# A change to a kernel

A Trainium2 kernel in raw Bass. Each change is traced through the code before it is run; then its result is given, and at the end why.

## The inputs

From the reference program:

~~~python
kernel_name = 'mk_gnn_resnorm_d4_gnn_r32_1283e8'
~~~

The reference program's inputs, by name, type and shape:

~~~text
x: float32 [50000, 128]
src: int32 [25000]
dst: int32 [25000]
edge_attr_16: float32 [25000, 16]
edge_type_8: int32 [25000]
edge_weight: float32 [25000]
edge_weight1: float32 [25000, 1]
L0_gnn_Wl0: float32 [128, 128]
L0_gnn_bl0: float32 [128]
L0_gnn_Wr0: float32 [128, 128]
L0_gnn_Wl1: float32 [128, 128]
L0_gnn_bl1: float32 [128]
L0_gnn_Wr1: float32 [128, 128]
L0_gnn_Wl2: float32 [128, 128]
L0_gnn_bl2: float32 [128]
L0_gnn_Wr2: float32 [128, 128]
L1_gnn_bond_W: float32 [16, 128]
L1_gnn_bond_b: float32 [128]
L1_gnn_eps: float32 [1]
L1_gnn_W1: float32 [128, 256]
L1_gnn_b1: float32 [256]
L1_gnn_W2: float32 [256, 128]
L1_gnn_b2: float32 [128]
L2_gnn_t: float32 [128]
L2_gnn_W1: float32 [128, 128]
L2_gnn_b1: float32 [128]
L2_gnn_g1: float32 [128]
L2_gnn_be1: float32 [128]
L2_gnn_W2: float32 [128, 128]
L2_gnn_b2: float32 [128]
L2_gnn_g2: float32 [128]
L2_gnn_be2: float32 [128]
L2_gnn_Wt: float32 [128, 128]
L2_gnn_bt: float32 [128]
L3_gnn_W1: float32 [8, 128, 128]
L3_gnn_loop_w1: float32 [128, 128]
L3_gnn_b1: float32 [128]
L3_gnn_W2: float32 [8, 128, 128]
L3_gnn_loop_w2: float32 [128, 128]
L3_gnn_b2: float32 [128]
~~~

## The kernel

This version passes the check below. Parts that the changes do not touch are left out, as marked.

~~~python
from contextlib import ExitStack
import concourse.bass as bass
from concourse import mybir
F32 = mybir.dt.float32
F16 = mybir.dt.float16
I32 = mybir.dt.int32
U16 = mybir.dt.uint16
ALU = mybir.AluOpType
ACT = mybir.ActivationFunctionType
AX = mybir.AxisListType
P = 128
N, E, D = 50000, 25000, 128
TILES = -(-E // P)
LAST = E - (TILES - 1) * P
BATCH = 7
BATCHES = TILES // BATCH
RING = 4
HALF = 512
PAIR = 2 * HALF
ROWS = HALF // P
LW = 2
WORD = 1 << 16
NPAIR = -(-N // PAIR)
NHALF = 2 * NPAIR
BLOCKS = PAIR // P
TOP = N - PAIR
EVERY = 3
GROUP = 2
# ... lines 29 to 34 stand in the diff
TURNS = BATCHES // RING
EPS = 1e-5
assert TILES % BATCH == 0 and BATCHES % RING == 0 and TILES % 2 == 0
SAGE, GIN, GCN, RGCN = "sage", "gin", "gcn", "rgcn"
class Round:
    def __init__(self, kind, layer, source, out, res=None, relu=False, norm=False):
        self.kind, self.layer, self.source, self.out = kind, layer, source, out
        self.res, self.relu, self.norm = res, relu, norm
class Counted:
    def __init__(self, semaphore, base):
        self.semaphore, self.base = semaphore, base
class StepSemaphores:
    PAIRS = ("loaded", "put", "feature_stored", "residual", "scaled_stored", "dinv_loaded")
    NAMES = ("taken", "high", "low", "every", "out", "feature", "rows", "rows_copied", "turned", "turn_copied", "agg",
             "bn", "var", "std", "rstd", "moved", "normed", "copied", "turned_edges", "masked_done", "masked_used",
             "hidden_made", "hidden_done", "scaled", "emb_done", "emb_used", "gelu_done", "weighed_edges",
             "gain_step", "gained", "bn2", "var2", "std2", "rstd2", "moved2", "normed2", "sum_made")
    def __init__(self, shared, totals, part, rel):
        def one(name, total, used=True):
            at = Counted(shared[name], totals[name])
            totals[name] += total * used
            return at
        def pair(name, total, used=True):
            return [one(f"{name}{a}", total, used) for a in range(2)]
        rows, last, gin, gcn, two = part == 0, part >= 2, part == 3, part >= 4, part == 5
        self.loaded, self.stored = pair("loaded", 16 * NPAIR), pair("put", 16 * NPAIR)
        self.batch_in = one("taken", 0 if rel else BATCHES + gin)
        self.hi_done = one("high", (1 + rel) * BATCHES)
        self.lo_done = one("low", (1 + rel) * BATCHES)
        self.every_ready = one("every", NHALF)
        self.out_done = one("out", NHALF)
        self.feature_done = one("feature", NHALF)
        self.rows_done = one("rows", NHALF)
        self.rows_copied = one("rows_copied", NHALF)
        self.turned = one("turned", NHALF, rows or two)
        self.turn_copied = one("turn_copied", NHALF, rows or two)
        self.agg_done = one("agg", NHALF, rows and not rel)
        self.feature_stored = pair("feature_stored", 16 * NPAIR, not last or two)
        self.scaled_stored = pair("scaled_stored", 16 * NPAIR, gin)
        self.scaled = one("scaled", NPAIR, gin or part == 4)
        self.dinv_loaded = pair("dinv_loaded", 16 * NPAIR, gcn)
        self.gain_step, self.gained = one("gain_step", NPAIR, gcn), one("gained", NPAIR, gcn)
        self.bn2, self.var2, self.std2 = one("bn2", NPAIR, two), one("var2", NPAIR, two), one("std2", NPAIR, two)
        self.rstd2, self.moved2, self.normed2 = one("rstd2", NPAIR, two), one("moved2", NPAIR, two), one("normed2", NPAIR, two)
        self.sum_made = one("sum_made", NHALF, two)
        self.hidden_made = one("hidden_made", 2 * NHALF, gin)
        self.hidden_done = one("hidden_done", 2 * NHALF, gin)
        self.emb_done = one("emb_done", 2 * BATCHES + 2, gin)
        self.emb_used = one("emb_used", 2 * BATCHES + 4, gin)
        self.gelu_done = one("gelu_done", BATCHES + 1, gin)
        self.weighed = one("weighed_edges", BATCHES + 1, gin)
        self.res_loaded = pair("residual", 16 * NPAIR, last and part != 4)
        self.bn_done = one("bn", NHALF, last)
        self.var_done = one("var", NPAIR, last)
        self.std_done = one("std", NPAIR, last)
        self.rstd_done = one("rstd", NPAIR, last)
        self.moved = one("moved", NPAIR, last)
        self.normed = one("normed", NPAIR, last)
        self.copied = one("copied", BATCHES + 1, rel)
        self.et_done = one("turned_edges", 2 * (BATCHES + 2), rel)
        self.masked_done = one("masked_done", REL * (2 * BATCHES + 1), rel)
        self.masked_used = one("masked_used", REL * (2 * BATCHES + 1), rel)
class RoundSemaphores:
    def __init__(self, weights_in, weights_before, oh_ready, oh_used):
        self.weights_in, self.weights_before = weights_in, weights_before
        self.oh_ready, self.oh_used = oh_ready, oh_used
ROUNDS = [
    Round(SAGE, 0, "x", "s1", relu=True),
# ... lines 103 to 113 left out
def build_gnn(nc, A, out_ap, rounds=ROUNDS):
    ctx = ExitStack()
    with ctx:
# ... lines 117 to 129 left out
        type_dram = nc.dram_tensor("type_scratch", (BATCHES, BATCH * P), F16, kind="Internal").ap()
        dinv_dram = nc.dram_tensor("dinv_scratch", (NHALF, HALF), F32, kind="Internal").ap()
        raw = sb("raw", [P, RING * BATCH, D])
        msg = sb("msg", [P, TILES, 2 * D], F16)
        edge_v = sb("edge_v", [P, BATCH, D])
        attr_now = sb("attr_now", [P, P])
        src_i = sb("src_i", [P, TILES], I32)
        dst_f = sb("dst_f", [P, TILES])
        ew = sb("ew", [P, TILES])
        ew1 = sb("ew1", [P, TILES])
        type_in = sb("type_in", [P, RING, BATCH * P], F16)
        ecol = sb("ecol", [P, TILES, 4], F16)
        onehot = sb("onehot", [P, 2 * EVERY + MORE * GROUP, HALF], F16)
# ... lines 143 to 161 left out
        inv_e = sb("inv_e", [P, TILES])
# ... lines 163 to 188 left out
        dst_i = flat(res_in[:, 0:2, :])[:, 0:TILES].bitcast(I32)
        etype_f = flat(o[:, 2:4, :])[:, 0:TILES]
        etype_i = flat(res_in[:, 2:4, :])[:, 0:TILES].bitcast(I32)
        dst_rows = res_in[0:HT, 4:6, :].bitcast(I32)
        before, diag = (edge_v[:, k, :] for k in range(2))
# ... lines 194 to 197 left out
        tile_no, odd_f = flat(v[:, 2:4, :])[:, 0:TILES], flat(v[:, 4:6, :])[:, 0:2 * NPAIR + 2]
# ... lines 199 to 205 left out
        earlier_m, later_m = (more_masked[0:HT, k, 0:2 * TILES].rearrange("p (q t) -> p q t", q=2) for k in range(2))
        run_wide = more_masked[0:HT, 2, :].rearrange("p (k e) -> p k e", e=P)
        equal = more_masked[0:HT, 3, 0:TILES]
        back_sb = more_masked[:, 3, TILES:2 * TILES]
        at_first, at_last = flat(o2[:, 0:2, :])[:, 0:TILES], flat(o2[:, 2:4, :])[:, 0:TILES]
# ... lines 211 to 221 left out
        type_rows = msg[0:HT, 0:2, 0:P]
# ... lines 223 to 235 left out
        first_b, last_b = p_wide[:, 0, 0:TILES], p_wide[:, 0, TILES:2 * TILES]
        in_tile, back_p = p_agg[:, 0, 0:TILES], p_agg[:, 1, 0:TILES]
        earlier_p, later_p = p_dense[:, 1, 0:TILES], p_edge[:, 0:TILES]
# ... lines 239 to 252 left out
        gathered = [sem(f"gathered{q}") for q in range(RING)]
# ... lines 254 to 289 left out
        S = [StepSemaphores(shared, totals, part_of(rd), rd.kind == RGCN) for rd in rounds]
        weights_in = sem("weights_in")
        weights_of = [16 * len(round_weights(rd)) if rd.kind != SAGE else 0 for rd in rounds]
        R = [RoundSemaphores(weights_in, sum(weights_of[:r]), sem(f"oh_ready{r}"), sem(f"oh_used{r}"))
             for r in range(len(rounds))]
# ... lines 295 to 300 left out
        def packed(entries, kind):
            return nc.values_load_multi_w_load_instructions(
                entries, engines=[kind], min_val=0, max_val=(1 << 31) - 1,
                skip_runtime_bounds_check_because="entries that the setup computes and clamps")[1]
        def group_of(eng, word):
            return eng.snap((word & (WORD - 1)).with_bounds(min_val=0, max_val=WORD - 1))
        def tile_in(eng, word):
            return eng.snap(((word >> 16) & 255).with_bounds(min_val=0, max_val=TILES - EVERY))
        def batch_in_word(eng, word):
            return eng.snap(((word >> 24) & 31).with_bounds(min_val=0, max_val=BATCHES))
        def tile_of(t0, i0, i, j):
            return (t0 + (i - i0) * GROUP + (EVERY + j)).with_bounds(min_val=0, max_val=TILES - 1)
        def ring_place(i, j):
            return ((i % MORE) * GROUP + (2 * EVERY + j)).with_bounds(
                min_val=2 * EVERY, max_val=2 * EVERY + MORE * GROUP - 1)
        def each_batch(eng, e0, e1, body):
            with eng.If(e0 < e1):
                with eng.Fori(e0, e1) as e:
                    body(e.with_bounds(min_val=0, max_val=BATCHES - 1))
        def wait_apart(eng, semaphore, value):
            if isinstance(semaphore, Counted):
                semaphore, value = semaphore.semaphore, value + semaphore.base
            eng.wait_ge(semaphore, value)
            eng.sem_inc(passed, 1)
# ... lines 325 to 339 left out
        def wait(eng, counted, value):
            if not isinstance(value, int) or value > 0:
                eng.wait_ge(counted.semaphore, value + counted.base)
# ... lines 343 to 353 left out
        def pair_list(eng, kind, row):
            first, second, third = packed(words[0:1, bass.ds(row, 3)], kind)
            i1 = group_of(eng, second)
            return ((tile_in(eng, first), group_of(eng, first), i1),
                    (tile_in(eng, second), i1, group_of(eng, third), tile_in(eng, third))), (first, second, third)
# ... lines 359 to 370 left out
        def early_batches(eng, kind, body):
            (word,) = packed(words[0:1, 2:3], kind)
            end = eng.snap(((word >> 24) & 31).with_bounds(min_val=1, max_val=BATCHES))
            if body:
                with eng.Fori(0, end) as e:
                    body(e.with_bounds(min_val=0, max_val=BATCHES - 1))
# ... lines 377 to 379 left out
        def _(sp):
# ... lines 381 to 385 left out
            sp.dma_start(dst_rows[0:HT - 1, 1, :],
                         flat_dst[HT * P:(TILES - 1) * P].rearrange("(p e) -> p e", e=P)).then_inc(edges_in, 16)
            sp.dma_start(dst_rows[HT - 1:HT, 1, 0:LAST],
                         flat_dst[(TILES - 1) * P:E].rearrange("(p e) -> p e", p=1)).then_inc(edges_in, 16)
# ... lines 390 to 396 left out
            def sage(r, rd, k):
# ... lines 398 to 467 left out
                def step(it):
# ... lines 469 to 494 left out
                    elif k == 1:
# ... lines 496 to 501 left out
                    elif k == 1:
# ... lines 503 to 529 left out
                    sage(r, rd, rd.layer)
                    continue
                sage(r, rd, part_of(rd))
            all_stored(sp, len(rounds) - 1)
        @block.gpsimd
        def _(pool):
            nc.gpsimd.iota(col_i[:, :], pattern=[[1, ROWS], [ROWS, P]], base=0, channel_multiplier=0).then_inc(iotas, 1)
            nc.gpsimd.iota(lane_i[:, :], pattern=[[1, 2 * P]], base=0, channel_multiplier=0).then_inc(iotas, 1)
            nc.gpsimd.iota(odd_i[:, :], pattern=[[2, NPAIR + 1], [4, 2]], base=-1, channel_multiplier=0).then_inc(iotas, 1)
            nc.gpsimd.iota(row_i[:, :], pattern=[[0, 1]], base=0, channel_multiplier=1).then_inc(iotas, 1)
            nc.gpsimd.iota(base_i[:, :], pattern=[[-PAIR, NPAIR], [HALF, 2]], base=TOP,
                           channel_multiplier=0).then_inc(iotas, 1)
            pool.wait_ge(edges_in, 16 * edge_loads)
            def gather_batch(r, src_d, e):
                for j in range(BATCH):
                    t = e * BATCH + j
                    nc.gpsimd.indirect_dma_start(
                        out=raw[:, (e % RING) * BATCH + j, :], out_offset=None, in_=src_d,
                        in_offset=bass.IndirectOffsetOnAxis(ap=src_i[:, t:t + 1], axis=0),
                    ).then_inc(gathered[e % RING], 16)
            def gin_edges(r, src_d):
                q = S[r]
                pool.dma_start(attr_now[0:BATCH * DE, :], A["edge_attr_16"][0:1, :, :].rearrange("o f e -> f (o e)")
                               ).then_inc(gathered[0], 16)
                all_stored(pool, r - 1)
                def attributes(e):
                    wait(pool, q.emb_done, 2 * e)
                    pool.dma_start(attr_now[0:BATCH * DE, :], A["edge_attr_16"][e:e + 1, :, :].rearrange("o f e -> f (o e)")
                                   ).then_inc(gathered[e % RING], 16)
                def gather(e):
                    if e >= RING:
                        wait(pool, q.emb_used, 2 * (e - RING + 1) + 2)
                    gather_batch(r, src_d, e)
                def hand_over(e):
                    if e < BATCHES:
                        pool.wait_ge(gathered[e % RING], 16 * (per_batch[r] * (e // RING + 1) + landed_before[r]))
                    pool.sem_inc(q.batch_in.semaphore, 1)
                def weigh(e):
                    wait(pool, q.gelu_done, e + 1)
                    at = min(e, BATCHES - 1) * BATCH
                    share = ew1[:, at:at + BATCH].unsqueeze(2).to_broadcast([P, BATCH, D])
                    nc.gpsimd.tensor_tensor(edge_v[:, :, :], edge_v[:, :, :], share, ALU.mult
                                            ).then_inc(q.weighed.semaphore, 1)
                gather(0)
                hand_over(0)
                gather(1)
                for e in range(BATCHES + 1):
                    weigh(e)
                    if e + 1 < BATCHES:
                        attributes(e + 1)
                    if e + 2 < BATCHES:
                        gather(e + 2)
                    if e < BATCHES:
                        hand_over(e + 1)
            def sage(r, src_d, rel, weight):
                q = S[r]
                if rel:
                    pool.wait_ge(types_stored, 16)
                def hand_over(e):
                    slot = e % RING
                    pool.wait_ge(gathered[slot], 16 * (per_batch[r] * (e // RING + 1) + landed_before[r]))
                    if rel:
                        wait(pool, q.et_done, 2 * e + 2)
                        nc.gpsimd.tensor_copy(edge_v[:, :, :], raw[:, slot * BATCH:(slot + 1) * BATCH, :]
                                              ).then_inc(q.copied.semaphore, 1)
                        return
                    if e == 0 and r == 0:
                        pool.wait_ge(inv_ready, 1)
# ... lines 598 to 603 stand in the diff
                    gather_batch(r, src_d, e)
                    if rel:
                        if e >= RING:
                            wait(pool, q.lo_done, 2 * (e - RING + 1))
                        pool.dma_start(type_in[:, e % RING, :], type_dram[e:e + 1, :].partition_broadcast(P)
                                       ).then_inc(gathered[e % RING], 16)
                    if e > 2:
# ... lines 611 to 617 stand in the diff
            for r, rd in enumerate(rounds):
                s = R[r]
                src_d = dram[rd.source]
                if rd.kind == GIN:
                    gin_edges(r, src_d)
                    continue
                if r:
                    all_stored(pool, r - 1)
                sage(r, src_d, int(rd.kind == RGCN), ew if rd.kind == GCN else inv_e)
        @block.scalar
        def _(act):
            PT = mybir.EngineType.Activation
            act.wait_ge(lists_in, 16)
            act.wait_ge(sage_weights_in, 16 * len(sage_weights))
            def sage(r, k, rel):
                q = S[r]
                def gelu(e):
                    wait_apart(act, q.emb_used, 2 * e + 4)
                    nc.scalar.activation(flat(edge_v[:, :, :]), flat(edge_v[:, :, :]), ACT.Gelu
                                         ).then_inc(q.gelu_done.semaphore, 1)
                def batch(e):
                    if k == 3:
                        wait_apart(act, q.weighed, e + 1)
                        nc.scalar.activation(msg[:, bass.ds(e * BATCH, BATCH), 0:D], edge_v[:, :, :], ACT.Copy
                                             ).then_inc(q.hi_done.semaphore, 1)
                        gelu(e + 1)
                        return
                    if not rel:
                        wait_apart(act, q.batch_in, e + 1)
                    if rel:
                        for part, (j0, j1) in enumerate(QUARTERS):
                            wait_apart(act, q.masked_used, e * (2 * REL) + (REL * (part + 2)))
                            nc.scalar.activation(
                                msg[:, bass.ds(e * BATCH + j0, j1 - j0), 0:D],
                                related[part][:, 0:(j1 - j0) * D].rearrange("p (j d) -> p j d", d=D), ACT.Copy
                                ).then_inc(q.hi_done.semaphore, 1)
                        return
                    nc.scalar.activation(msg[:, bass.ds(e * BATCH, BATCH), 0:D],
                                         raw[:, bass.ds((e % RING) * BATCH, BATCH), :], ACT.Copy).then_inc(q.hi_done.semaphore, 1)
                def batches(it):
                    if rel or k == 3:
                        if exists(it + 1):
                            each_batch(act, *batch_list(act, PT, it + 1), batch)
                        return
                    if is_zero(it):
                        each_batch(act, *batch_list(act, PT, 1), batch)
                    if exists(it + 2):
                        each_batch(act, *batch_list(act, PT, it + 2), batch)
                def turn_copy(it, a):
                    if not exists(it):
                        return
                    wait(act, q.turned, it * 2 + (a + 1))
                    wait(act, q.out_done, it * 2 + (a - 1))
                    nc.scalar.activation(h_t[:, a, :], p_tr[:, :], ACT.Copy).then_inc(q.turn_copied.semaphore, 1)
                def sums_out(it, a):
                    if not exists(it):
                        return
                    wait(act, q.out_done, it * 2 + (a + 1))
                    wait(act, q.hidden_made, it * 4 + (2 * a - 2))
                    nc.scalar.activation(agg_t[:, a, :], p_agg[:, a, :], ACT.Copy).then_inc(q.feature_done.semaphore, 1)
                def hidden(it, a):
                    if not exists(it):
                        return
                    wait(act, q.rows_done, it * 2 + (a - 1))
                    for m in range(2):
                        wait(act, q.hidden_made, it * 4 + (2 * a + m + 1))
                        nc.scalar.activation(hid[:, a, m, :], p_wide[:, m, :], ACT.Relu, bias=b1_col[:, m:m + 1]
                                             ).then_inc(q.hidden_done.semaphore, 1)
# ... lines 686 to 769 left out
                def step(it):
# ... lines 771 to 795 left out
                    elif k == 1:
# ... lines 797 to 800 left out
                    elif k == 3:
# ... lines 802 to 818 left out
                elif k == 3:
                    sums_out(0, 0)
                elif k < 3:
# ... lines 822 to 834 left out
        def _(pe):
# ... lines 836 to 861 left out
                nc.tensor.matmul(in_tile[:, q * HT:(q + 1) * HT], run[:, q * P:(q + 1) * P], ident[0:HT, 0:HT],
                                 start=q == 0, stop=True, skip_group_check=True)
            for k, (sums, which) in enumerate(((earlier_p, earlier_m), (later_p, later_m))):
                for q in range(2):
                    last = nc.tensor.matmul(sums, run_wide[:, 2 * k + q, :], which[:, q, :], start=q == 0, stop=q == 1)
            last.then_inc(pe_prep, 1)
            pe.wait_ge(prep_to_pe, 6)
            nc.tensor.matmul(in_tile, mirror, back_sb, start=False, stop=True, skip_group_check=True).then_inc(pe_prep, 1)
            pe.wait_ge(lists_in, 16)
            pe.wait_ge(sage_weights_in, 16 * len(sage_weights))
            def sage(r, k, rel):
                q, rounds_s = S[r], R[r]
                pe.sem_inc(rounds_s.oh_used, MORE)
                if k >= 3:
                    pe.wait_ge(constants, constants_of[k])
                if k == 3:
                    for b in range(ROWS):
                        last = nc.tensor.transpose(p_dense[0:NHALF, 0, b * P:(b + 1) * P],
                                                   dinv_blocks[:, b * NHALF:(b + 1) * NHALF], ident[:, :])
                    last.then_inc(dinv_turned, 1)
                    pe.wait_ge(dinv_copied, 1)
                    pe.sem_inc(q.emb_used.semaphore, 2)
                if rel:
                    pe.sem_inc(q.et_done.semaphore, 2)
                    pe.sem_inc(q.masked_used.semaphore, REL)
                into = p_dense if rel else p_wide
                def embed(e):
                    wait_apart(pe, q.batch_in, e + 1)
                    for part, (j0, j1) in enumerate(QUARTERS):
                        wait_apart(pe, q.emb_used, 2 * e + (part + 1))
                        nc.tensor.matmul(embedded[part][:, 0:(j1 - j0) * D], attr_now[0:BATCH * DE + 1, :],
                                         flat(bond[0:BATCH * DE + 1, j0:j1, :]), start=True, stop=True
                                         ).then_inc(q.emb_done.semaphore, 1)
                def batch(e):
                    if k == 3:
                        embed(e + 1)
                        return
                    for part in range(2):
                        wait_apart(pe, q.lo_done, e * 2 + (part - 1))
                        products(e, part)
                        turn_edges(e + 1, part)
                def turn_edges(e, part):
                    if part == 0:
                        wait_apart(pe, q.copied, e + 1)
                    j0, j1 = QUARTERS[part]
                    for j in range(j0, j1):
                        last = nc.tensor.transpose(p_wide[:, part, (j - j0) * P:(j - j0 + 1) * P],
                                                   edge_v[:, j, :], ident[:, :])
                    last.then_inc(q.et_done.semaphore, 1)
                def products(e, part):
                    j0, j1 = QUARTERS[part]
                    for m in range(REL):
                        wait(pe, q.masked_done, e * (2 * REL) + (part * REL + m + 1))
                        for j in range(j1 - j0):
                            last = nc.tensor.matmul(
                                related[part][:, j * D:(j + 1) * D], masked[m][:, j * P:(j + 1) * P],
                                w[:, m, :], start=m == 0 and j == 0, stop=True, skip_group_check=True)
                        last.then_inc(q.masked_used.semaphore, 1)
                def item(a, t, slot, first):
                    oh = tile_ap(onehot, slot)
                    if k == 2 and not rel:
                        for b in range(4):
                            nc.tensor.matmul(p_dense[:, a, 4 * b:4 * b + 4],
                                             flat(onehot[:, bass.ds(slot, 1), b * P:(b + 1) * P]), tile_ap(ecol, t),
                                             start=first and b == 0, stop=True, skip_group_check=True)
                    nc.tensor.matmul(p_agg[:, a, :], tile_ap(msg, t, 0, D), oh, start=first, stop=True,
                                     skip_group_check=True)
                    return nc.tensor.matmul(p_agg[:, a, :], tile_ap(msg, t, D, 2 * D), oh, start=False, stop=True,
# ... lines 930 to 935 stand in the diff
                        item(a, (t0 + j).with_bounds(min_val=0, max_val=TILES - 1), EVERY * a + j, j == 0)
                    with pe.If(i0 < i1):
                        with pe.Fori(i0, i1) as i:
                            wait_apart(pe, rounds_s.oh_ready, i + 1)
                            for j in range(GROUP):
                                last = item(a, tile_of(t0, i0, i, j), ring_place(i, j), False)
                            last.then_inc(rounds_s.oh_used, 1)
                def first_half(it, a, these):
                    items(it, a, these)
                    if k >= 3:
                        wait(pe, q.loaded[a], it * 16 + 16)
                        for b in range(4):
                            last = nc.tensor.matmul(p_agg[:, a, b * P:(b + 1) * P], h_in[:, 4 * a + b, :],
                                                    scaled_ident if k == 3 else two_ident,
                                                    start=False, stop=True, skip_group_check=True)
                        last.then_inc(q.out_done.semaphore, 1)
                        return
                    if k:
                        wait(pe, q.loaded[a], it * 16 + 16)
                        nc.tensor.matmul(p_agg[:, a, :], w[:, REL if rel else 3 if k == 1 else 5, :], half_buf(h_in, a), start=False,
                                         stop=True, skip_group_check=True).then_inc(q.out_done.semaphore, 1)
                        return
                    wait(pe, q.loaded[a], it * 16 + 16)
                    wait(pe, q.turn_copied, it * 2 + a)
                    for b in range(4):
                        last = nc.tensor.transpose(p_tr[:, b * P:(b + 1) * P], h_in[:, 4 * a + b, :], ident[:, :])
                    last.then_inc(q.turned.semaphore, 1)
                def second_half(it, a):
                    if not exists(it):
                        return
                    wait(pe, q.turn_copied, it * 2 + (a + 1))
                    if rel:
                        nc.tensor.matmul(p_agg[:, a, :], w[:, REL, :], h_t[:, a, :], start=False, stop=True,
                                         skip_group_check=True).then_inc(q.out_done.semaphore, 1)
                        return
                    wait(pe, q.feature_done, it * 2 + (a - 1))
                    nc.tensor.matmul(p_dense[:, a, :], w[:, 1, :], h_t[:, a, :], start=True, stop=False)
                    wait(pe, q.agg_done, it * 2 + (a + 1))
                    nc.tensor.matmul(p_dense[:, a, :], w[:, 0, :], agg_t[:, a, :], start=False, stop=True
                                     ).then_inc(q.out_done.semaphore, 1)
                def hidden(it, a):
                    if not exists(it):
                        return
                    wait(pe, q.feature_done, it * 2 + (a + 1))
                    for m in range(2):
                        wait(pe, q.hidden_done, it * 4 + (2 * a + m - 1))
                        nc.tensor.matmul(p_wide[:, m, :], w[:, m, :], agg_t[:, a, :], start=True, stop=True
                                         ).then_inc(q.hidden_made.semaphore, 1)
                def biased_rows(it, a):
                    if not exists(it):
                        return
                    wait(pe, q.rows_copied, it * 2 + (a - 1))
                    nc.tensor.matmul(p_dense[:, a, :], ones_half, bias_parts, start=True, stop=True, skip_group_check=True)
                    wait(pe, q.hidden_done, it * 4 + (2 * a + 2))
                    for m in range(2):
                        for b in range(4):
                            last = nc.tensor.matmul(p_dense[:, a, b * D:(b + 1) * D], hid[:, a, m, b * P:(b + 1) * P],
                                                    w[:, 2 + m, :], start=False, stop=True, skip_group_check=True)
                    last.then_inc(q.rows_done.semaphore, 1)
                def layer_rows(it, a):
                    if not exists(it):
                        return
                    wait(pe, q.rows_copied, it * 2 + (a - 1))
                    nc.tensor.matmul(p_dense[:, a, :], ones_half, bias_parts, start=True, stop=True, skip_group_check=True)
                    wait(pe, q.feature_done, it * 2 + (a + 1))
                    for b in range(4):
                        last = nc.tensor.matmul(p_dense[:, a, b * D:(b + 1) * D], agg_t[:, a, b * P:(b + 1) * P],
# ... lines 1003 to 1032 left out
                def step(it):
                    if exists(it + 1):
                        if k == 3:
                            these, (now, after) = odd_list(pe, PT, it * 2 + 1)
                        elif rel:
# ... lines 1038 to 1041 left out
                    elif exists(it):
                        now = single_list(pe, PT, it * 2 + 1)
                    if k == 3:
# ... lines 1045 to 1050 left out
                        if exists(it + 1):
                            wait_apart(pe, q.lo_done, these[1])
# ... lines 1053 to 1077 left out
                    if exists(it + 1):
                        if rel:
                            wait_apart(pe, q.lo_done, these[0] * 2)
# ... lines 1081 to 1095 left out
                wait_apart(pe, q.lo_done, end * (1 + rel))
# ... lines 1097 to 1112 left out
        def _(dve):
# ... lines 1114 to 1131 left out
            V.tensor_copy(tile_no, lane_i[:, 0:TILES])
# ... lines 1133 to 1146 left out
            last_tile = dst_f[:, TILES - 1:TILES]
# ... lines 1148 to 1151 left out
            rest = flat(u[:, 0:2, :])[:, 0:TILES]
            part = [ecol[:, 0:TILES, k:k + 1].rearrange("p t o -> p (t o)") for k in range(3)]
            link(V.tensor_copy(part[0], ew[:, :]))
            link(V.tensor_tensor(rest, ew[:, :], part[0], ALU.subtract))
            link(V.tensor_copy(part[1], rest))
            link(V.tensor_tensor(rest, rest, part[1], ALU.subtract))
# ... lines 1158 to 1182 left out
            link(V.tensor_scalar(first, first, float(TILES - EVERY), None, ALU.min))
            link(V.tensor_scalar(last1, first, float(EVERY), None, ALU.add))
            link(V.tensor_tensor(last1, last1, far, ALU.max))
            link(V.scalar_tensor_tensor(out=some, in0=last1, scalar=float(-EVERY), in1=first,
                                        op0=ALU.add, op1=ALU.subtract))
            link(V.tensor_scalar(o[g, 1, 0:GROUPS], colf[g, 0:GROUPS], float(GROUP), some, ALU.mult, ALU.is_lt))
            link(V.tensor_reduce(n_items[g, :], o[g, 1, 0:GROUPS], AX.X, ALU.add))
            link(V.tensor_scalar(some, n_items[g, :], float(-GROUP), float(TILES - EVERY), ALU.mult, ALU.add))
            link(V.tensor_tensor(first, first, some, ALU.min))
            link(V.tensor_scalar(last1, n_items[g, :], float(GROUP), float(EVERY), ALU.mult, ALU.add))
# ... lines 1193 to 1197 left out
            link(V.tensor_scalar(seen, colf[g, g], rowf[g, 0:1], 0.0, ALU.subtract, ALU.max))
# ... lines 1199 to 1201 left out
            link(V.tensor_scalar(o[g, 1, 0:BATCHES], colf[g, 0:BATCHES], float(BATCH), needed, ALU.mult, ALU.is_lt))
            link(V.tensor_reduce(n_batches[g, :], o[g, 1, 0:BATCHES], AX.X, ALU.add))
            link(V.tensor_scalar(some, rowf[g, :], 1.0 / 3.0, 0.5, ALU.mult, ALU.add))
            link(V.tensor_scalar(some, some, float(BATCHES), None, ALU.min))
            link(V.tensor_tensor(n_batches[g, :], n_batches[g, :], some, ALU.max))
            link(V.tensor_scalar(far, rowf[g, :], float(NHALF - 1), float(BATCHES), ALU.is_equal, ALU.mult))
# ... lines 1208 to 1233 left out
            dve.wait_ge(pe_prep, 4)
            V.tensor_copy(type_rows, p_tr[0:HT, 0:2 * P].rearrange("p (q e) -> p q e", e=P)).then_inc(types_ready, 1)
            link(V.tensor_copy(tiles_back, p_dense[0:HT, 1, 0:RUN]))
            runs(run_back, same_back, tiles_back)
            for q in range(2):
                link(V.tensor_scalar(equal, first_b[0:HT, :], last_col[q], None, ALU.is_equal))
                link(V.scalar_tensor_tensor(out=earlier_m[:, q, :], in0=tile_no[0:HT, :], scalar=tile_col[q],
                                            in1=equal, op0=ALU.is_gt, op1=ALU.mult))
                link(V.tensor_scalar(equal, last_b[0:HT, :], first_col[q], None, ALU.is_equal))
                link(V.scalar_tensor_tensor(out=later_m[:, q, :], in0=tile_no[0:HT, :], scalar=tile_col[q],
                                            in1=equal, op0=ALU.is_lt, op1=ALU.mult))
                V.tensor_scalar(run_wide[:, q, :], ones[0:HT, :], run[:, q * P + P - 1:q * P + P], None, ALU.mult)
                V.tensor_scalar(run_wide[:, 2 + q, :], ones[0:HT, :], run_back[:, q * P + P - 1:q * P + P], None, ALU.mult)
            V.drain().then_inc(prep_to_pe, 1)
            V.tensor_tensor(at_first, dst_f[:, :], first_b, ALU.is_equal)
            link(V.tensor_tensor(at_last, dst_f[:, :], last_b, ALU.is_equal))
            dve.wait_ge(pe_prep, 5)
            V.tensor_copy(back_sb, back_p)
            V.drain().then_inc(prep_to_pe, 1)
            V.tensor_tensor(at_first, at_first, earlier_p, ALU.mult)
            link(V.tensor_tensor(at_last, at_last, later_p, ALU.mult))
            link(V.tensor_tensor(at_first, at_first, at_last, ALU.add))
            dve.wait_ge(pe_prep, 6)
            link(V.tensor_tensor(at_first, at_first, in_tile, ALU.add))
            link(V.tensor_scalar(at_first, at_first, -1.0, 1.0, ALU.add, ALU.max))
            V.reciprocal(inv_e[:, :], at_first).then_inc(inv_ready, 1)
            dve.wait_ge(types_stored, 16)
            dve.wait_ge(lists_in, 16)
            def sage_round(r, k, rel):
                q, rounds_s = S[r], R[r]
                def embedded_sum(e):
                    wait_apart(dve, q.batch_in, e + 1)
                    for part, (j0, j1) in enumerate(QUARTERS):
                        wait_apart(dve, q.emb_done, 2 * e + (part + 1))
                        V.tensor_tensor(
                            edge_v[:, j0:j1, :], raw[:, bass.ds((e % RING) * BATCH + j0, j1 - j0), :],
                            embedded[part][:, 0:(j1 - j0) * D].rearrange("p (j d) -> p j d", d=D), ALU.add
                            ).then_inc(q.emb_used.semaphore, 1)
                def masks(e, part):
                    j0, j1 = QUARTERS[part]
                    wait_apart(dve, q.et_done, e * 2 + (part + 3))
                    cols = slice(0, (j1 - j0) * P)
                    for m in range(REL):
                        wait(dve, q.masked_used, e * (2 * REL) + (part * REL + m + 1))
                        V.scalar_tensor_tensor(
                            out=masked[m][:, cols],
                            in0=flat(type_in[:, bass.ds(e % RING, 1), j0 * P:j1 * P]), scalar=float(m),
                            in1=p_wide[:, part, cols], op0=ALU.is_equal, op1=ALU.mult
                            ).then_inc(q.masked_done.semaphore, 1)
                def low_part(e, part):
                    j0, j1 = QUARTERS[part]
                    wait(dve, q.hi_done, e * 2 + (part + 1))
                    V.tensor_tensor(msg[:, bass.ds(e * BATCH + j0, j1 - j0), D:2 * D],
                                    related[part][:, 0:(j1 - j0) * D].rearrange("p (j d) -> p j d", d=D),
                                    msg[:, bass.ds(e * BATCH + j0, j1 - j0), 0:D], ALU.subtract
                                    ).then_inc(q.lo_done.semaphore, 1)
                def batch(e):
                    if k == 3:
                        wait_apart(dve, q.hi_done, e + 1)
                        V.tensor_tensor(msg[:, bass.ds(e * BATCH, BATCH), D:2 * D], edge_v[:, :, :],
                                        msg[:, bass.ds(e * BATCH, BATCH), 0:D], ALU.subtract
                                        ).then_inc(q.lo_done.semaphore, 1)
                        wait_apart(dve, q.lo_done, e + 1)
                        embedded_sum(e + 1)
                        return
                    if rel:
                        masks(e, 1)
                        masks(e + 1, 0)
# ... lines 1302 to 1307 stand in the diff
                                    msg[:, bass.ds(e * BATCH, BATCH), 0:D], ALU.subtract).then_inc(q.lo_done.semaphore, 1)
                def compare(it, a, slot, t):
                    return V.tensor_scalar(tile_ap(onehot, slot), iota[:, :], dst_f[:, bass.ds(t, 1)],
                                           negbase[:, bass.ds(it * 2 + a, 1)], ALU.subtract, ALU.is_equal)
                def first_onehots(it, a, t0):
                    if k:
                        wait(dve, q.out_done, it * 2 + (a - 1))
                    elif rel:
                        wait(dve, q.turned, it * 2 + (a - 1))
                    for j in range(EVERY):
                        last = compare(it, a, EVERY * a + j, (t0 + j).with_bounds(min_val=0, max_val=TILES - 1))
                    last.then_inc(q.every_ready.semaphore, 1)
                def more_onehots(it, a, these):
                    t0, i0, i1 = these
                    with dve.If(i0 < i1):
                        with dve.Fori(i0, i1) as i:
                            dve.wait_ge(rounds_s.oh_used, i + 1)
                            for j in range(GROUP):
                                last = compare(it, a, ring_place(i, j), tile_of(t0, i0, i, j))
                            last.then_inc(rounds_s.oh_ready, 1)
                def next_items(it):
                    if not exists(it + 1):
                        if exists(it):
                            more_onehots(it, 1, single_list(dve, PT, it * 2 + 1))
                        return None, None, None
                    if rel or k == 3:
                        these, (now, after) = odd_list(dve, PT, it * 2 + 1)
                        each_batch(dve, *these, batch)
                        ahead = None
                    elif exists(it + 2):
                        (e0, e1, e2), (now, after) = later_list(dve, PT, it * 2 + 1)
                        if is_zero(it):
                            each_batch(dve, e0, e1, batch)
                        ahead = (e1, e2)
                    else:
                        now, after = pair_list(dve, PT, it * 2 + 1)[0]
                        ahead = None
                    more_onehots(it, 1, now)
                    return after[:3], after[3], ahead
                def onehots(it, these):
                    first_onehots(it, 0, these[0])
                    more_onehots(it, 0, these)
                def batches_ahead(these):
                    if these:
                        each_batch(dve, *these, batch)
                def sums(it, a):
                    if k or rel or not exists(it):
                        return
                    wait(dve, q.turned, it * 2 + (a + 1))
                    wait(dve, q.out_done, it * 2 + (a - 1))
                    V.tensor_copy(agg_t[:, a, :], p_agg[:, a, :]).then_inc(q.agg_done.semaphore, 1)
                def degrees(it, a):
                    if k != 2 or rel or not exists(it):
                        return
                    wait_apart(dve, q.out_done, it * 2 + (a + 1))
                    V.tensor_reduce(deg[:, bass.ds(it * BLOCKS + 4 * a, 4)],
                                    p_dense[:, a, 0:16].rearrange("p (b c) -> p b c", c=4)[:, :, 0:3], AX.X, ALU.add)
                def add(it, a):
                    if k < 2 or not exists(it):
                        return
                    wait(dve, q.rows_done, it * 2 + (a + 1))
                    wait(dve, q.res_loaded[a], it * 16 + 16)
                    if a == 0:
                        wait(dve, q.normed, it - 1)
                    V.tensor_tensor(v_ring[:, bass.ds((it % 2) * BLOCKS + 4 * a, 4), :],
                                    (p_dense if rel or k == 3 else p_wide)[:, a, :].rearrange("p (b d) -> p b d", d=D),
                                    res_in[:, 4 * a:4 * a + 4, :], ALU.add).then_inc(q.rows_copied.semaphore, 1)
                def statistics(it, a):
# ... lines 1376 to 1549 left out
            def exact_parts(row, parts):
                link(V.tensor_copy(part_half[0], row[0:3, :]))
                link(V.tensor_tensor(part_rest, row[0:3, :], part_half[0], ALU.subtract))
                link(V.tensor_copy(part_half[1], part_rest))
                link(V.tensor_tensor(part_rest, part_rest, part_half[1], ALU.subtract))
# ... lines 1555 to 1600 left out
def kernel(**inputs):
# ... lines 1602 to 1606 left out
    def by_tile(a):
        full = _np.zeros(TILES * P, a.dtype)
        full[:E] = a.reshape(E)[::-1]
        return _np.ascontiguousarray(full.reshape(TILES, P).T)
    def by_batch(a):
        full = _np.zeros((TILES * P, DE), a.dtype)
        full[:E] = a[::-1]
        return _np.ascontiguousarray(full.reshape(BATCHES, BATCH, P, DE).transpose(0, 1, 3, 2)).reshape(
            BATCHES, BATCH * DE, P)
    nc = _bacc.Bacc("TRN2", target_bir_lowering=False, num_devices=1)
    laid = {"dst_flat": _np.ascontiguousarray(_np.asarray(inputs["dst"])[::-1])}
    for name, a in inputs.items():
# ... lines 1619 to 1621 left out
        elif name == "edge_attr_16":
            a = by_batch(a)
        elif name == "L1_gnn_b1":
# ... lines 1625 to 1633 left out
~~~

## The check

Each version is built for the chip and then run in the instruction-level simulator with its race detector on. The run must end, and the outputs must be finite and agree with the reference within bounds. A version can fail by a data race, a semaphore race, a deadlock, NaN or inf, wrong values, a read of memory that it has not written, or a refusal by the build. The simulator fills memory that was never written with NaN and refuses most reads of bytes that still belong to an earlier tile.

## Change 1, to the kernel above

~~~diff
--- before.py
+++ after.py
@@ -29,6 +29,8 @@
 MORE = 2
 AHEAD = RING - 1
 REL = 8
+LOW_ON_POOL = (2, 4, 5)
+ROW7 = 9363
 DE = 16
 HT = TILES // 2
 GROUPS = -(-TILES // GROUP)
@@ -598,6 +600,14 @@
                     mine = raw[:, slot * BATCH:(slot + 1) * BATCH, :]
                     share = weight[:, e * BATCH:(e + 1) * BATCH].unsqueeze(2).to_broadcast([P, BATCH, D])
                     nc.gpsimd.tensor_tensor(mine, mine, share, ALU.mult).then_inc(q.batch_in.semaphore, 1)
+                def low_halves(e):
+                    if r not in LOW_ON_POOL:
+                        return
+                    wait(pool, q.hi_done, e + 1)
+                    nc.gpsimd.tensor_tensor(msg[:, e * BATCH:(e + 1) * BATCH, D:2 * D],
+                                            raw[:, e % RING * BATCH:(e % RING + 1) * BATCH, :],
+                                            msg[:, e * BATCH:(e + 1) * BATCH, 0:D], ALU.subtract
+                                            ).then_inc(q.lo_done.semaphore, 1)
                 for e in range(BATCHES):
                     if e >= RING:
                         wait(pool, q.copied if rel else q.lo_done, e - RING + 1)
@@ -611,7 +621,14 @@
                         hand_over(e - 1)
                     elif e < 2:
                         hand_over(e)
+                    if e == 2:
+                        low_halves(0)
+                        low_halves(1)
+                    elif e > 3:
+                        low_halves(e - 2)
                 hand_over(BATCHES - 1)
+                low_halves(BATCHES - 2)
+                low_halves(BATCHES - 1)
                 if rel:
                     wait(pool, q.copied, BATCHES)
                     pool.sem_inc(q.copied.semaphore, 1)
@@ -930,6 +947,10 @@
                                             skip_group_check=True)
                 def items(it, a, these):
                     t0, i0, i1 = these[:3]
+                    if r in LOW_ON_POOL:
+                        last_batch = pe.snap(((((t0 + (i1 - i0) * GROUP + (EVERY - 1)).with_bounds(
+                            min_val=0, max_val=TILES - 1) * ROW7) >> 16) & 31).with_bounds(min_val=0, max_val=BATCHES - 1))
+                        wait_apart(pe, q.lo_done, last_batch + 1)
                     wait(pe, q.feature_done if k or rel else q.agg_done, it * 2 + (a - 1))
                     wait_apart(pe, q.every_ready, it * 2 + (a + 1))
                     for j in range(EVERY):
@@ -1302,6 +1323,8 @@
                         low_part(e, 0)
                         low_part(e, 1)
                         return
+                    if r in LOW_ON_POOL:
+                        return
                     wait(dve, q.hi_done, e + 1)
                     V.tensor_tensor(msg[:, bass.ds(e * BATCH, BATCH), D:2 * D],
                                     raw[:, bass.ds((e % RING) * BATCH, BATCH), :],
~~~

### Trace

1. The hunks in order.
- Constants `LOW_ON_POOL = (2, 4, 5)` and `ROW7 = 9363`.
- Pool `low_halves(e)`: reads `raw` slot e%4 and the high half of `msg`, writes `msg[..., D:2*D]`, waits on `hi_done`, increments `lo_done`.
- Pool call sites: two calls at e == 2, one at each e > 3, and two after the last `hand_over`.
- PE `items`: computes a register `last_batch` and waits on `lo_done`.
- DVE `batch`: returns before its `hi_done` wait and its subtract in those rounds.

2. Call count on Pool. TILES = 196, BATCH = 7, BATCHES = 28, RING = 4. e=0 and e=1 make no call. e=2 makes low 0 and low 1. e=3 makes none. e=4 makes low 2, and a middle trip e=14 makes low 12. e=27 makes low 25, and the tail makes 26 and 27. That is 28 increments, the same as `one("low", (1 + rel) * BATCHES)` for a round with rel = 0, so the next round's base still holds.

3. Could Pool block on its own counter? At the top of trip e it waits `lo_done >= e - RING + 1`. At e=4 it needs 1 and has issued 2. At e=5 it needs 2 and has issued 3. At e=27 it needs 24, and low 24 was issued at e=26, so 25 are issued. The wait is met by earlier instructions of the same queue.

4. Could Pool and ACT wait on each other? low(e-2) waits `hi_done >= e-1`. ACT's `batch(e-2)` waits `batch_in >= e-1`. `hand_over(0)` runs at e=0 and `hand_over(1)` at e=1, so low 0 and low 1 at e=2 are covered. `hand_over(2)` runs at e=3. At e=4 `hand_over(3)` precedes low 2, and the tail's `hand_over(27)` precedes low 26 and 27. In the other direction, ACT batch e needs `hand_over(e)`, which runs after at most low(e-1). That needs only ACT batches up to e-1, already behind ACT's loop. No cycle lies between the two.

5. Could the loop through PE close? ACT prepares `batch_list(act, PT, it + 2)` in step it, with list 1 at the first step. The high halves for a pair are therefore requested ahead of its items. After hi(e), Pool reaches low(e) with only gathers, multiplies and earlier lows in between, none of which waits on PE output of the same round. The index PE waits for must not exceed the batches in the lists. The setup counts batches by comparing b·7 with `needed`, which gives at least floor((last1-1)/7)+1 batches. `last_batch + 1` is that least number for the same window. Part of the list arithmetic is left out, but the printed count agrees.

6. Is `last_batch` right? The last item in `items` is i = i1-1, j = 1, so `tile_of` gives t0 + (n-1)·2 + 3 + 1 = t0 + 2n + 2. The new expression is t0 + n·2 + (EVERY - 1), the same. With n = 0 it is t0 + 2, the last of the three fixed tiles. The division: 6·9363 = 56178, >>16 is 0; 7·9363 = 65541, gives 1; 13·9363 = 121719, gives 1; 188·9363 = 1760244, gives 26; 189·9363 = 1769607, gives 27; 195·9363 = 1825785, gives 27. The excess over 65536/7 is too small to cross a boundary in 0..195. The product fits an integer register, and `& 31` keeps 27.

7. Does PE see written low halves? Formerly, from pair 1 on, DVE's in-order stream put the subtract before the onehots behind `every_ready`. Now PE waits `lo_done >= last_batch + 1` before the first `item`. Increments come from one engine, and each low(e) is in queue order. The Trainium skill's GPSIMD page warns that Q7 cores do not wait for each other between instructions, but says an instruction completes only when all eight cores are done and its writes have landed. The semaphore is attached to that instruction. Each count thus stands for whole batches as the cores work through them in order.

8. Does low(e) read settled bytes? `raw` was scaled by Pool in `hand_over(e)`, whose completion gives `batch_in`. ACT waits for that, writes the high half and increments `hi_done`, and Pool waits for that. Both inputs are ordered through semaphores, and partitions stay the same per core.

9. Can a gather overwrite `raw` under low(e)? gather(e) into slot e%4 comes after `wait(... q.lo_done, e - RING + 1)`, so low(e-4) has completed, which itself followed the ACT read. The mult of e writes a different slot from low(e-2). For the next round, slot 0 was last read by low(24). Pool passes `all_stored(pool, r - 1)`, which depends on PE's final items. The setup's `far` term gives the last half all 28 batches, and PE also has `wait_apart(pe, q.lo_done, end * (1 + rel))`. The stores themselves are in left-out lines.

10. `msg` across rounds: Pool overwrites low halves that PE read in round r-1. `all_stored(pool, r - 1)` precedes `sage(...)`, and the stored rows result from those matmuls. High and low columns are disjoint for ACT(e+1) and Pool(e).

11. Is the shared semaphore "low" raced when its incrementing engine changes? DVE increments of round r-1 precede the stores Pool awaits before round r. In the following round DVE needs `hi_done`, which needs increments posted by Pool after `all_stored`. Waits carry `base`, so counts of different rounds do not mix.

12. Operand legality: `raw` fp32 and `msg` fp16, both in SBUF, output fp16. GpSimd touches no PSUM. Shapes are all [128, 7, 128]. The exact difference in fp32 is rounded once to fp16, as DVE did. Sharing the DVE port only costs time.

13. The DVE removal: the removed wait protected only the removed subtract. `compare` reads `dst_f`, `iota` and `negbase`. The `each_batch` loops become empty but still form valid control flow; whether an empty loop troubles the builder is not visible.

14. Round kinds 2, 4, 5: the `ROUNDS` list is left out. If one were RGCN, both engines would write low halves and `lo_done` would be overcounted. If one were GIN, Pool would take `gin_edges` and the DVE `k == 3` branch would return earlier, harmlessly. Nothing printed shows such a mismatch.

15. Weighing. The riskiest new access is PE's read of `msg` low halves now written by Pool. It closes with `wait_apart(pe, q.lo_done, last_batch + 1)`, whose index was verified. Slot reuse and liveness also close. The remaining risk is the unseen kinds of the rounds, the empty DVE loops and the extra PE registers. The forecast is a pass.

Verdict before the run: it passes the check (chance of passing: 79 in 100).

### Result

The version passed the check. It also gave the right result on a Trainium2 chip.

## Why change 1 passed

A near version failed with a data race:

~~~text
RaceCondition: Single-core race (core 0)
READ(msg) without proper synchronization with prior op WRITE(msg) which is Pool instruction #709, but this READ is only synchronized with Pool instructions through #708.
Prior Instruction I-3328 :  PL TensorTensor wait:S[high]>=83 out=[dt.float16@msg_set+46720:[[50176, 128], [256, 7], [1, 128]]] in=[dt.float32@raw_set+1792:[[3584, 128], [1, 896]], dt.float16@msg_set+46592:[[50176, 128], [256, 7], [1, 128]]] op=AluOpType.subtract  update:S[low]++1
[cut]
~~~

From that version to this one:

~~~diff
--- before.py
+++ after.py
@@ -31,4 +31,5 @@
 REL = 8
 LOW_ON_POOL = (2, 4, 5)
+ROW7 = 9363
 DE = 16
 HT = TILES // 2
@@ -947,4 +948,8 @@
                 def items(it, a, these):
                     t0, i0, i1 = these[:3]
+                    if r in LOW_ON_POOL:
+                        last_batch = pe.snap(((((t0 + (i1 - i0) * GROUP + (EVERY - 1)).with_bounds(
+                            min_val=0, max_val=TILES - 1) * ROW7) >> 16) & 31).with_bounds(min_val=0, max_val=BATCHES - 1))
+                        wait_apart(pe, q.lo_done, last_batch + 1)
                     wait(pe, q.feature_done if k or rel else q.agg_done, it * 2 + (a - 1))
                     wait_apart(pe, q.every_ready, it * 2 + (a + 1))
~~~

The change moves the low-half subtract of `msg` from DVE to Pool in rounds 2, 4 and 5. Before, from pair 1 on, DVE ran `wait(dve, q.hi_done, e + 1)` and the subtract ahead of the one-hots on its own queue. There, PE's `wait_apart(pe, q.every_ready, ...)` therefore covered both halves of `msg`. With the early return in DVE's `batch`, that wait and subtract no longer stand behind `every_ready`.

What keeps PE right is `wait_apart(pe, q.lo_done, last_batch + 1)` ahead of the first `item`. `last_batch` divides the window's last tile, t0 + 2n + 2, by 7. Pool's `low_halves(e)` first waits on `hi_done`, so this one count orders ACT's high half and Pool's low half.

The near version differs only by lacking `ROW7` and that wait. Its message names Pool instruction #709 writing `msg_set+46720`. The matching high half starts at 46592 = 182 · 256, which is tile 182, batch 26. `S[high]>=83` is 27 plus a base of 56. The reader is synchronized only through #708. The reader's line is cut; it is likely PE's matmul on `tile_ap(msg, t, D, 2 * D)`. The rule, an ordering wait between a write and a read on another engine, comes from the message and from the Trainium skill's statement that engines synchronize only through semaphores.

The trace in hindsight. Step 7 decided it, with the arithmetic of step 6: PE lost DVE's cover and regained it through `lo_done`. The recounts hold: 28 increments, 189 · 9363 = 1769607 giving 27, slot 0 last used by batch 24.

Step 13 is false in "the removed wait protected only the removed subtract". DVE's `hi_done` wait also ordered ACT's high-half writes before PE, through `every_ready`. Now PE gets that order through Pool's `hi_done` wait and `lo_done`.

Steps 5, 9, 10, 11 and 14 leaned on left-out lines: list arithmetic, stores and `ROUNDS`. The result settles, for the runs made, that the loops emptied in step 13 build and that the round kinds of step 14 cause no failure.

To carry over. When a producer moves from one engine to another, list every consumer that was ordered only through the old engine's queue and waits, and check that each now waits on a count that covers the last item it reads.
